# Routing pipeline of a fused gated cross-attention and MoE kernel: deeper running-count buffer, row-store and layer-norm ordering, later first gather, reordered list build

A Trainium2 kernel in raw Bass, reviewed for correctness before it was run.

## The reference

~~~python
import numpy as np
import jax
import jax.numpy as jnp
def _softmax(x, axis=-1):
    return jax.nn.softmax(x, axis=axis)
def _gelu(x):
    return jax.nn.gelu(x, approximate=True)
def _silu(x):
    return jax.nn.silu(x)
def _sigmoid(x):
    return jax.nn.sigmoid(x)
def _layernorm(x, axis=-1, eps=1e-05):
    m = jnp.mean(x, axis=axis, keepdims=True)
    v = jnp.var(x, axis=axis, keepdims=True)
    return (x - m) / jnp.sqrt(v + eps)
def _scatter_add(tgt, idx, src, axis=0):
    return tgt.at[idx].add(src)
def _segment_sum(src, seg, n):
    return jax.ops.segment_sum(src, seg, n)
kernel_name = 'mk_flamingo_gated_d1_seqx_r4_f1c723'
def setup_inputs(seed: int=0):
    np.random.seed(seed)
    _w = jnp.asarray
    def _rec_inputs():
        import jax
        import jax.numpy as jnp
        _rk = jax.random.key(seed)
        x = 7.22e-05 + 1 * jax.random.normal(jax.random.fold_in(_rk, 1), (4, 512, 512), jnp.float32)
        _lenS = 512 - jax.random.randint(jax.random.fold_in(_rk, 7), (4,), 0, max(1, 512 // 4) + 1, jnp.int32)
        _lenS2 = 512 - jax.random.randint(jax.random.fold_in(_rk, 8), (4,), 0, max(1, 512 // 4) + 1, jnp.int32)
        _ctx_1024P = jax.random.normal(jax.random.fold_in(_rk, 11), (4, 16, 256), jnp.float32)
        _ctx_1024c = jax.random.dirichlet(jax.random.fold_in(_rk, 511), 0.3 * jnp.ones((16,), jnp.float32), (4, 512))
        _ctx_1024t = jnp.einsum('bsk,bkd->bsd', _ctx_1024c, _ctx_1024P)
        _ctx_1024t = _ctx_1024t * jax.lax.rsqrt(jnp.mean(jnp.square(_ctx_1024t)) + 1e-12) * 0.953939
        ctx_1024 = 2.81802e-05 + 1.00001 * (_ctx_1024t + 0.3 * jax.random.normal(jax.random.fold_in(_rk, 611), (4, 512, 256), jnp.float32))
        _g = jax.random.normal(jax.random.fold_in(_rk, 9001), (2, 1), jnp.float32)
        _g = jnp.sign(_g) * jnp.maximum(jnp.abs(_g), 1.0) + (_g == 0) * 1.0
        g_xattn = _g[0]
        g_ffn = _g[1]
        return (x, ctx_1024, g_xattn, g_ffn)
    x, ctx_1024, g_xattn, g_ffn = _rec_inputs()
    def _L0_xattn_setup():
        import jax, jax.numpy as jnp
        import numpy as np
        key = jax.random.key(seed)
        ks = jax.random.split(key, 6)
        B, L, N, C, D = (8, 128, 512, 256, 128)
        return {'teacher_logits': jax.random.normal(ks[0], (B, L, N), dtype=jnp.float32), 'teacher_features': jax.random.normal(ks[1], (B, N, C), dtype=jnp.float32), 'Wq': jax.random.normal(ks[2], (D, C), dtype=jnp.float32) * (1.0 / np.sqrt(C)), 'bq': jnp.zeros((D,), dtype=jnp.float32), 'Wk': jax.random.normal(ks[3], (D, C), dtype=jnp.float32) * (1.0 / np.sqrt(C)), 'bk': jnp.zeros((D,), dtype=jnp.float32)}
    _L0_xattn_all = _L0_xattn_setup()
    _L0_xattn_in = {k: v for k, v in _L0_xattn_all.items() if k in ('Wq', 'bq', 'Wk', 'bk')}
    del _L0_xattn_all
    def _L0_ffn_setup():
        import jax, jax.numpy as jnp
        import numpy as np
        H = 512
        F = 352
        E = 64
        TOP_K = 6
        CAP = 128
        SCALE = 1.0
        F_SH = 2 * F
        B, S = (1, 512)
        key = jax.random.key(seed)
        ks = jax.random.split(key, 8)
        s = 0.02
        return {'hidden_states': jax.random.normal(ks[0], (B, S, H), jnp.float32), 'gate_w': jax.random.normal(ks[1], (E, H), jnp.float32) * s, 'w_gate': jax.random.normal(ks[2], (E, H, F), jnp.float32) * s, 'w_up': jax.random.normal(ks[3], (E, H, F), jnp.float32) * s, 'w_down': jax.random.normal(ks[4], (E, F, H), jnp.float32) * s, 'sh_gate': jax.random.normal(ks[5], (F_SH, H), jnp.float32) * s, 'sh_up': jax.random.normal(ks[6], (F_SH, H), jnp.float32) * s, 'sh_down': jax.random.normal(ks[7], (H, F_SH), jnp.float32) * s}
    _L0_ffn_all = _L0_ffn_setup()
    _L0_ffn_in = {k: v for k, v in _L0_ffn_all.items() if k in ('gate_w', 'w_gate', 'w_up', 'w_down', 'sh_gate', 'sh_up', 'sh_down')}
    del _L0_ffn_all
    return {'x': x, 'ctx_1024': ctx_1024, 'g_xattn': g_xattn, 'g_ffn': g_ffn, 'L0_xattn_Wq': _L0_xattn_in['Wq'], 'L0_xattn_bq': _L0_xattn_in['bq'], 'L0_xattn_Wk': _L0_xattn_in['Wk'], 'L0_xattn_bk': _L0_xattn_in['bk'], 'L0_ffn_gate_w': _L0_ffn_in['gate_w'], 'L0_ffn_w_gate': _L0_ffn_in['w_gate'], 'L0_ffn_w_up': _L0_ffn_in['w_up'], 'L0_ffn_w_down': _L0_ffn_in['w_down'], 'L0_ffn_sh_gate': _L0_ffn_in['sh_gate'], 'L0_ffn_sh_up': _L0_ffn_in['sh_up'], 'L0_ffn_sh_down': _L0_ffn_in['sh_down']}
def reference(x, ctx_1024, g_xattn, g_ffn, L0_xattn_Wq, L0_xattn_bq, L0_xattn_Wk, L0_xattn_bk, L0_ffn_gate_w, L0_ffn_w_gate, L0_ffn_w_up, L0_ffn_w_down, L0_ffn_sh_gate, L0_ffn_sh_up, L0_ffn_sh_down):
    import jax
    import jax.numpy as jnp
    def _L0_xattn_ref(teacher_logits, teacher_features, Wq, bq, Wk, bk):
        import jax, jax.numpy as jnp
        import numpy as np
        query = jnp.einsum('bnc,dc->bnd', teacher_features, Wq) + bq
        key = jnp.einsum('bnc,dc->bnd', teacher_features, Wk) + bk
        energy = jnp.einsum('bnd,bmd->bnm', query, key)
        attention = jax.nn.softmax(energy, axis=-1)
        x_m = jnp.einsum('bln,bmn->blm', teacher_logits, attention)
        return x_m
    def _L0_ffn_ref(hidden_states, gate_w, w_gate, w_up, w_down, sh_gate, sh_up, sh_down):
        import jax, jax.numpy as jnp
        import numpy as np
        H = 512
        F = 352
        E = 64
        TOP_K = 6
        CAP = 128
        SCALE = 1.0
        F_SH = 2 * F
        B, S = (1, 512)
        b, s, _ = hidden_states.shape
        x = hidden_states.reshape(-1, H)
        T = x.shape[0]
        logits = x.astype(jnp.float32) @ gate_w.astype(jnp.float32).T
        scores = jax.nn.softmax(logits, axis=-1)
        topk_w, topk_idx = jax.lax.top_k(scores, TOP_K)
        topk_w = topk_w * SCALE
        eid = topk_idx.reshape(-1)
        x_exp = jnp.repeat(x, TOP_K, axis=0)
        order = jnp.argsort(eid)
        eid_s = eid[order]
        counts = jnp.bincount(eid, length=E)
        starts = jnp.cumsum(counts) - counts
        pos = jnp.arange(T * TOP_K) - starts[eid_s]
        valid = pos < CAP
        pos_c = jnp.where(valid, pos, CAP)
        buf = jnp.zeros((E, CAP + 1, H), x.dtype).at[eid_s, pos_c].set(x_exp[order])
        g = jax.nn.silu(jnp.einsum('ech,ehf->ecf', buf, w_gate))
        u = jnp.einsum('ech,ehf->ecf', buf, w_up)
        d = jnp.einsum('ecf,efh->ech', g * u, w_down)
        out_s = jnp.where(valid[:, None], d[eid_s, pos_c], 0.0)
        out_exp = jnp.zeros_like(out_s).at[order].set(out_s)
        y = jnp.einsum('tkh,tk->th', out_exp.reshape(T, TOP_K, H), topk_w)
        y = y.astype(x.dtype).reshape(b, s, H)
        gs = jax.nn.silu(hidden_states @ sh_gate.T)
        us = hidden_states @ sh_up.T
        y = y + gs * us @ sh_down.T
        return y
    x = x + jnp.tanh(g_xattn[0]) * _L0_xattn_ref(_layernorm(x, axis=-1), ctx_1024, L0_xattn_Wq, L0_xattn_bq, L0_xattn_Wk, L0_xattn_bk)
    x = x + jnp.tanh(g_ffn[0]) * _L0_ffn_ref(_layernorm(x, axis=-1), L0_ffn_gate_w, L0_ffn_w_gate, L0_ffn_w_up, L0_ffn_w_down, L0_ffn_sh_gate, L0_ffn_sh_up, L0_ffn_sh_down)
    return x
_drawn_inputs = setup_inputs
def setup_inputs(seed=0):
    import zlib
    import numpy as np
    out = dict(_drawn_inputs(seed))
    spreads = {'L0_xattn_bq': (0.0, 0.1), 'L0_xattn_bk': (0.0, 2.0)}
    factors = {'L0_ffn_gate_w': 8.0,
     'L0_ffn_w_gate': 8.0,
     'L0_ffn_w_up': 8.0,
     'L0_ffn_w_down': 8.0,
     'L0_ffn_sh_gate': 8.0,
     'L0_ffn_sh_up': 8.0,
     'L0_ffn_sh_down': 8.0}
    for name, (base, spread) in spreads.items():
        noise = np.random.default_rng([zlib.crc32(name.encode()), seed]).standard_normal(out[name].shape)
        drawn = base * np.exp(spread * noise) if base else spread * noise
        out[name] = jnp.asarray(drawn.astype(out[name].dtype))
    for name, factor in factors.items():
        out[name] = (out[name] * factor).astype(out[name].dtype)
    return out
~~~

## The kernel before

This version failed with a data race:

~~~text
RaceCondition: Single-core race (core 0)
WRITE(run) without proper synchronization with prior op READ(run) which is PE instruction #176, but this WRITE is only synchronized with PE instructions through #174.
Prior Instruction I-2674 :  PE Matmult out=[dt.float32@PS6_set+64:[[512, 128], [1, 64]]] in=[dt.bfloat16@run_set:[[128, 128], [1, 64]], dt.bfloat16@ones_set:[[128, 128], [1, 128]]] start_tensor_calc=False stop_tensor_calc=True tile_size=(128, 128) tile_position=(0, 0)  update:S[pe_ps]++1
Current Instruction I-8028 : DVE TensorTensor wait:S[dve_mk]>=2 out=[dt.bfloat16@run_set:[[128, 128], [1, 64]]] in=[dt.bfloat16@run_set+64:[[128, 128], [1, 64]], dt.bfloat16@mk_set+64:[[128, 128], [1, 64]]] op=AluOpType.add  update:S[dve_run]++1
~~~

~~~python
import concourse.bass as bass
from concourse import mybir
from contextlib import ExitStack
P = 128
B, L, H, C, D = 4, 512, 512, 256, 128
T = B * L
E, F, TOPK, CAP = 64, 352, 6, 128
NT = T // P
NTB = L // P
FSH = 2 * F
ROW = H + E
GU = 4 * F
WALL = 2 * GU + 3 * H
ROWS = T + P
EPS = 1e-5
FP = mybir.dt.float32
FR = mybir.dt.float32r
I32 = mybir.dt.int32
ALU = mybir.AluOpType
ACT = mybir.ActivationFunctionType
AX = mybir.AxisListType
BF = mybir.dt.bfloat16
U32 = mybir.dt.uint32
SLOTS = E * CAP
ENTRY = 16
NPOS = 4
FOUND = -2.0e38
ABSENT = 3.0e38
FKS = [128, 128, F - 256]
LEAD = 4
LISTS = 3
SLACK = 4
QUOTA = 3
ST_I = 1
RS_DVE = 0
HI0 = 2
HI1 = 2
HI2 = 2
HI3 = 0
LO0 = 2
LO1 = 2
def plan_jobs():
    halves = [("s", t, h) for t in range(NT) for h in range(2)]
    jobs, rest = halves[:2 * LEAD], halves[2 * LEAD:]
    n = len(rest)
    for e in range(E):
        jobs.append(("e", e, 0))
        if rest and (e + 1) * n // (E - 3) > n - len(rest):
            jobs.append(rest.pop(0))
    assert not rest
    return jobs, 2 * LEAD
class Queue:
    def __init__(self, book):
        self.book, self.steps, self.seen = book, [], {}
    def wait(self, *toks):
        for tok in toks:
            if tok is None:
                continue
            name, val = tok
            if self.seen.get(name, 0) < val:
                self.seen[name] = val
                sem = self.book.sem(name)
                self.steps.append(lambda eng, s=sem, v=val: eng.wait_ge(s, v))
    def do(self, fn, tag=None, by=1):
        if tag is None:
            self.steps.append(fn)
            return None
        tok = self.book.tick(tag, by)
        sem = self.book.sem(tag)
        self.steps.append(lambda eng: fn(eng).then_inc(sem, by))
        return tok
    def replay(self, eng):
        for s in self.steps:
            s(eng)
class Book:
    def __init__(self, nc, ctx):
        self.nc, self.ctx, self.sems, self.count = nc, ctx, {}, {}
    def sem(self, name):
        if name not in self.sems:
            self.sems[name] = self.ctx.enter_context(self.nc.semaphore(name))
        return self.sems[name]
    def tick(self, name, by):
        self.count[name] = self.count.get(name, 0) + by
        return (name, self.count[name])
def build(nc, x, ctxt, gx, gf, wq, bq, wk, bk, gw, wg, wu, wd, sg, su, sd, cst, tab0, y, rows, table):
    ctx = ExitStack()
    book = Book(nc, ctx)
    sp, act, pe, dve, pool = (Queue(book) for _ in range(5))
    def sb(stack, name, shape, dt=FP):
        return stack.enter_context(nc.sbuf_tensor(name, shape, dt))
    jobs, lead = plan_jobs()
    NJ = len(jobs)
    ident = sb(ctx, "ident", [P, P])[:, :]
    SWH = [sb(ctx, f"SWH{s}", [P, WALL], FR) for s in range(2)]
    SWL = [sb(ctx, f"SWL{s}", [P, WALL], FR) for s in range(2)]
    RW = [sb(ctx, f"RW{s}", [P, WALL]) for s in range(2)]
    idx = sb(ctx, "idx", [P, E], I32)
    tg2 = sb(ctx, "tg2", [P, 4])
    tgx, tgf = tg2[:, 2:3], tg2[:, 3:4]
    tiny = sb(ctx, "tiny", [P, 64])
    PS = [ctx.enter_context(nc.psum_tensor(f"PS{i}", [P, 512], FP)) for i in range(8)]
    actx = ExitStack()
    xs0 = sb(actx, "xs0", [P, NTB, H])
    cxs = [sb(actx, f"cx{i}", [P, 2, L]) for i in range(2)]
    wqs = sb(actx, "wqs", [P, 2, D])
    wks = sb(actx, "wks", [P, 2, D])
    QT = sb(actx, "QT", [P, L])
    KT = sb(actx, "KT", [P, L])
    At = sb(actx, "At", [P, NTB, L])
    lTh = sb(actx, "lTh", [P, 4, L], FR)
    lTl = sb(actx, "lTl", [P, 4, L], FR)
    ATh = sb(actx, "ATh", [P, 4, L], FR)
    ATl = sb(actx, "ATl", [P, 4, L], FR)
    xs = [xs0, sb(actx, "xs1", [P, NTB, H])]
    bqk = sb(actx, "bqk", [P, 2])
    gws = sb(actx, "gws", [P, 4, E])
    l2T = sb(actx, "l2T", [P, 2, 4, P])
    r2 = sb(actx, "r2", [P, NTB, ROW])
    st = sb(actx, "st", [P, 2, NTB, 6])
    mv = sb(actx, "mv", [P, 2, NTB, 2])
    rs = sb(actx, "rs", [P, 2, 5, NTB])
    sm = sb(actx, "sm", [P, 3, NTB])
    cs = sb(actx, "cs", [P, P + E + NT * ENTRY])
    base, tokc = cs[:, P:P + E], cs[:, P + E:].rearrange("p (t k) -> p t k", k=ENTRY)
    tri = sb(actx, "tri", [P, P], BF)
    ones = sb(actx, "ones", [P, P], BF)
    v8 = sb(actx, "v8", [P, 2, 8])
    mr = sb(actx, "mr", [P, 2, E])
    rt = sb(actx, "rt", [P, 4, 4])
    mk = sb(actx, "mk", [P, 2, E], BF)
    run = sb(actx, "run", [P, 2, E], BF)
    key = sb(actx, "key", [P, 3, E])
    k8 = sb(actx, "k8", [P, 8])
    di = sb(actx, "di", [P, NPOS, 8], I32)
    lnx = sb(actx, "lnx", [P, NTB, H])
    tabs = lnx[0:E, :, :].rearrange("e a (s k) -> e (a s) k", k=ENTRY)
    actx.close()
    WH, WL = [None, None], [None, None]
    NXG = 3
    XG = [sb(ctx, f"XG{i}", [P, ROW]) for i in range(NXG)]
    xTh = [sb(ctx, f"xTh{i}", [P, 512], FR) for i in range(3)]
    xTl = [sb(ctx, f"xTl{i}", [P, 512], FR) for i in range(3)]
    sg_ = [sb(ctx, f"sgl{i}", [P, F]) for i in range(1)]
    hg = [sb(ctx, f"hg{i}", [P, 384]) for i in range(1)]
    hTh = [sb(ctx, f"hTh{i}", [P, 384], FR) for i in range(1)]
    hTl = [sb(ctx, f"hTl{i}", [P, 384], FR) for i in range(1)]
    ob = [sb(ctx, f"ob{i}", [P, H]) for i in range(2)]
    for i in range(2):
        WH[i], WL[i] = sb(ctx, f"WH{i}", [P, WALL], FR), sb(ctx, f"WL{i}", [P, WALL], FR)
    f32 = lambda ap: ap.bitcast(FP)
    dma = lambda q, out, in_, tag, **kw: q.do(lambda g: g.dma_start(out, in_, **kw), tag, 16)
    def load_x(b):
        sp.wait(x_free.get(b - 2), stored.get(b - 2))
        x_in[b] = dma(sp, xs[b % 2][:, :, :], x[b].rearrange("(i p) n -> p i n", p=P), f"in_x{b % 2}")
    def load_ctx(b):
        sp.wait(ctx_free.get(b - 2))
        c_in[b] = dma(sp, cxs[b % 2][:, :, :], ctxt[b].rearrange("(k p) n -> p k n", p=P), f"in_ctx{b % 2}")
    x_in, c_in, x_free, ctx_free, stored = {}, {}, {}, {}, {}
    load_x(0)
    load_ctx(0)
    for o, i in ((wqs, wq), (wks, wk)):
        w_in = dma(sp, o[:, :, :], i.rearrange("(k p) d -> p k d", p=P), "in_w")
    w_in = dma(sp, bqk[:, 0:1], bq, "in_w")
    w_in = dma(sp, bqk[:, 1:2], bk, "in_w")
    cst_in = dma(act, ident, cst[:, 0:P], "in_cst")
    cst_in = dma(act, cs[:, :], cst[:, P:], "in_cst")
    table0 = dma(act, table, tab0, "in_tab")
    g_in = dma(act, tg2[:, 0:1], gx.to_broadcast([P, 1]), "in_g")
    g_in = dma(act, tg2[:, 1:2], gf.to_broadcast([P, 1]), "in_g")
    gw_in = dma(act, gws[:, :, :], gw.rearrange("(p k) e -> p k e", k=4), "in_gw")
    raw_in, raw_free = {}, {}
    def unit(u):
        return slice({"G": 0, "U": GU, "D": 2 * GU}[u], {"G": GU, "U": 2 * GU, "D": WALL}[u])
    def load_raw(n, u):
        t = RW[n % 2]
        sp.wait(*raw_free.get((n - 2, u), ()))
        if n < 2:
            cols = slice(n * F, (n + 1) * F)
            g_, u_, d_ = sg[:, cols], su[:, cols], sd[n * F:(n + 1) * F, :]
        else:
            g_, u_, d_ = wg[n - 2], wu[n - 2], wd[n - 2]
        tag = f"raw{u}{n % 2}"
        if u in "GU":
            src = (g_ if u == "G" else u_).rearrange("(p k) f -> p k f", k=4)
            tok = dma(sp, t[:, unit(u)].rearrange("p (k f) -> p k f", k=4), src, tag)
        else:
            o = 2 * GU
            dma(sp, t[:, o:o + 2 * H].rearrange("p (k n) -> p k n", k=2),
                d_[0:256, :].rearrange("(k p) n -> p k n", p=P), tag)
            tok = dma(sp, t[0:FKS[2], o + 2 * H:o + 3 * H], d_[256:F, :], tag)
        raw_in[n, u] = tok
    load_raw(0, "G")
    load_x(1)
    set_ready, set_freed = {}, {}
    def pieces(u):
        if u in "GU":
            s = unit(u)
            return [(P, s.start, s.stop)]
        o = 2 * GU
        return [(P, o, o + 2 * H), (FKS[2], o + 2 * H, o + 3 * H)]
    def dest(n):
        return (SWH[n], SWL[n]) if n < 2 else (WH[n % 2], WL[n % 2])
    def split_high(q, n, u, what):
        h, _ = dest(n)
        q.wait(raw_in[n, u], *set_freed.get((n - 2, u), ()))
        for np_, a, b in pieces(u):
            if q is act:
                fn = lambda g, np_=np_, a=a, b=b: g.activation(h[0:np_, a:b], RW[n % 2][0:np_, a:b], ACT.Copy)
            else:
                fn = lambda g, np_=np_, a=a, b=b: g.tensor_copy(h[0:np_, a:b], RW[n % 2][0:np_, a:b])
            tok = q.do(fn, what)
        return tok
    def split_low(q, n, u, high, what):
        h, l = dest(n)
        q.wait(raw_in[n, u], *set_freed.get((n - 2, u), ()), high)
        for np_, a, b in pieces(u):
            tok = q.do(lambda g, np_=np_, a=a, b=b: g.tensor_tensor(
                l[0:np_, a:b], RW[n % 2][0:np_, a:b], f32(h[0:np_, a:b]), ALU.subtract), what)
        raw_free[n, u] = (tok,)
        set_ready[n, u] = (high, tok)
    shared_units = [(n, u) for n in range(2) for u in "GUD"]
    shared_high = {}
    def split_shared(hi, lo):
        while hi > len(shared_high) and len(shared_high) < 6:
            n, u = shared_units[len(shared_high)]
            shared_high[n, u] = split_high(act, n, u, "act_wh")
        for n, u in shared_units[len(early_done):lo]:
            split_low(pool, n, u, shared_high[n, u], "pool_wl")
            early.append((2 + n, u))
            early_done.append(1)
    early_done = []
    early = []
    def load_early():
        while early:
            load_raw(*early.pop(0))
    act.wait(g_in)
    tg_ready = act.do(lambda g: g.activation(tg2[:, 2:4], tg2[:, 0:2], ACT.Tanh), "act_tg")
    z = dve.do(lambda g: g.memset(At[:, 0:2, :], 0.0), "dve_z")
    sp.wait(z)
    zero = dma(sp, y[T:ROWS, :], At[:, 0, :], "out_z")
    zero = dma(sp, rows[T:ROWS, 0:H], At[:, 0, :], "out_z")
    zero = dma(sp, rows[T:ROWS, H:ROW], At[:, 1, 0:E], "out_z")
    dve.do(lambda g: g.memset(ones[:, :], 1.0), "dve_c")
    dve.do(lambda g: g.memset(run[:, 0, :], 0.0), "dve_c")
    dve.wait(cst_in)
    tri_ready = dve.do(lambda g: g.tensor_copy(tri[:, :], cs[:, 0:P]), "dve_c")
    nh = pool.do(lambda g: g.memset(rs[:, 0, 3, :], -0.5), "pool_nh")
    nh = pool.do(lambda g: g.memset(rs[:, 1, 3, :], -0.5), "pool_nh")
    ps_free = [() for _ in range(8)]
    def bn(w, src, i):
        return dve.do(lambda g: g.bn_stats(st[:, w, i, :], src[:, i, :]), "dve_st")
    def rstd(w, s, q=None):
        dve.wait(s)
        for i in range(NTB):
            s = dve.do(lambda g, i=i: g.bn_aggr(mv[:, w, i, :], st[:, w, i, :]), "dve_mv")
        ve, r, t = (rs[:, w, k, :] for k in range(3))
        if q is not dve:
            pool.wait(s, nh)
            s = pool.do(lambda g: g.tensor_scalar(ve, mv[:, w, :, 1], EPS, None, ALU.add), "pool_rs")
            pool.wait(s)
            s = pool.do(lambda g: g.tensor_tensor(r, ve, rs[:, w, 3, :], ALU.pow), "pool_rs")
            pool.wait(s)
            s = pool.do(lambda g: g.tensor_tensor(t, r, r, ALU.mult), "pool_rs")
            pool.wait(s)
            s = pool.do(lambda g: g.tensor_tensor(t, t, ve, ALU.mult), "pool_rs")
            pool.wait(s)
            s = pool.do(lambda g: g.tensor_scalar(t, t, -0.5, 1.5, ALU.mult, ALU.add), "pool_rs")
            pool.wait(s)
            s = pool.do(lambda g: g.tensor_tensor(r, r, t, ALU.mult), "pool_rs")
            pool.wait(s)
            s = pool.do(lambda g: g.tensor_tensor(t, mv[:, w, :, 0], r, ALU.mult), "pool_rs")
            pool.wait(s)
            s = pool.do(lambda g: g.tensor_scalar(rs[:, w, 4, :], t, -1.0, None, ALU.mult), "pool_rs")
            return s
        def step(fn):
            dve.wait(step.tok)
            step.tok = dve.do(fn, "dve_rs")
        step.tok = s
        step(lambda g: g.tensor_scalar(ve, mv[:, w, :, 1], EPS, None, ALU.add))
        step(lambda g: g.tensor_scalar(t.bitcast(I32), ve.bitcast(I32), 1, None, ALU.logical_shift_right))
        step(lambda g: g.tensor_scalar(r.bitcast(I32), t.bitcast(I32), -1.0, float(0x5F3759DF), ALU.mult, ALU.add))
        for _ in range(3):
            step(lambda g: g.scalar_tensor_tensor(out=t, in0=r, scalar=-0.5, in1=r, op0=ALU.mult, op1=ALU.mult))
            step(lambda g: g.tensor_tensor(t, t, ve, ALU.mult))
            step(lambda g: g.scalar_tensor_tensor(out=r, in0=t, scalar=1.5, in1=r, op0=ALU.add, op1=ALU.mult))
        step(lambda g: g.scalar_tensor_tensor(out=rs[:, w, 4, :], in0=mv[:, w, :, 0], scalar=-1.0, in1=r,
                                              op0=ALU.mult, op1=ALU.mult))
        return step.tok
    ln_free, ln_done, T_use = {}, {}, [0]
    rs1 = {}
    def stats1(b):
        dve.wait(x_in[b])
        for i in range(NTB):
            s = bn(0, xs[b % 2], i)
        rs1[b] = rstd(0, s)
    def apply1(b):
        act.wait(rs1[b], ln_free.get(b - 1), x_in[b])
        for i in range(NTB):
            ln_done[b, i] = act.do(lambda g, i=i: g.activation(
                lnx[:, i, :], xs[b % 2][:, i, :], ACT.Identity, bias=rs[:, 0, 4, i:i + 1],
                scale=rs[:, 0, 1, i:i + 1]), "act_ln")
    def t_bank(banks=(0, 4, 1, 5)):
        k = banks[T_use[0] % len(banks)]
        T_use[0] += 1
        return k
    lT_ready, xm_done = {}, {}
    def transpose_ln(b, i):
        k = 0
        pe.wait(ln_done[b, i], cst_in, *ps_free[k])
        for c in range(4):
            s = pe.do(lambda g, c=c: g.transpose(PS[k][:, c * P:(c + 1) * P], lnx[:, i, c * P:(c + 1) * P], ident),
                      "pe_tx" if c == 3 else None)
        act.wait(s, xm_done.get((b - 1, i)))
        src = PS[k][:, :].rearrange("p (c m) -> p c m", c=4)
        hi = act.do(lambda g: g.activation(lTh[:, :, i * P:(i + 1) * P], src, ACT.Copy), "act_lT")
        dve.wait(s, hi, xm_done.get((b - 1, i)))
        lo = dve.do(lambda g: g.tensor_tensor(
            lTl[:, :, i * P:(i + 1) * P], src, f32(lTh[:, :, i * P:(i + 1) * P]), ALU.subtract), "dve_lT")
        ps_free[k] = (hi, lo)
        ln_free[b] = s
        lT_ready[b, i] = (hi, lo)
    qk_ready, en_done, at_ready, at_free, AT_ready = {}, {}, {}, {}, {}
    def project(b, which=(0, 1)):
        pe.wait(c_in[b], w_in)
        for k in which:
            w, o = ((wqs, QT), (wks, KT))[k]
            bank = 6 + k
            pe.wait(*ps_free[bank])
            for c in range(2):
                s = pe.do(lambda g, w=w, c=c, bank=bank: g.matmul(PS[bank][:, :], w[:, c, :], cxs[b % 2][:, c, :],
                                                                  start=(c == 0), stop=(c == 1)),
                          "pe_pj" if c == 1 else None)
            act.wait(s, w_in, en_done.get(b - 1))
            t = act.do(lambda g, k=k, o=o, bank=bank: g.activation(o[:, :], PS[bank][:, :], ACT.Identity,
                                                                   bias=bqk[:, k:k + 1]), "act_qk")
            ps_free[bank] = (t,)
        ctx_free[b] = s
        qk_ready[b] = t
    exp_done = {}
    def inverse(b, m):
        dve.wait(exp_done[b, m])
        inv[b, m] = dve.do(lambda g: g.reciprocal(sm[:, 2, m:m + 1], sm[:, 1, m:m + 1]), "dve_rc")
    def normalise(b, m):
        act.wait(inv[b, m])
        at_ready[b, m] = act.do(lambda g: g.activation(At[:, m, :], At[:, m, :], ACT.Copy,
                                                       scale=sm[:, 2, m:m + 1]), "act_at")
    inv, top = {}, {}
    def energy(b, m):
        pe.wait(qk_ready[b])
        bank = 2 + m % 2
        pe.wait(*ps_free[bank])
        s = pe.do(lambda g: g.matmul(PS[bank][:, :], QT[:, m * P:(m + 1) * P], KT[:, :], start=True, stop=True),
                  "pe_en")
        en_done[b] = s
        scored[b, m] = s
    scored = {}
    def maximum(b, m):
        dve.wait(scored[b, m])
        top[b, m] = dve.do(lambda g: g.tensor_reduce(sm[:, 0, m:m + 1], PS[2 + m % 2][:, :], AX.X, ALU.max,
                                                     negate=True), "dve_mx")
    def exponent(b, m):
        act.wait(scored[b, m], top[b, m], at_free.get(b - 1), zero)
        a = act.do(lambda g: g.activation(At[:, m, :], PS[2 + m % 2][:, :], ACT.Exp, bias=sm[:, 0, m:m + 1],
                                          accum_out=sm[:, 1, m:m + 1]), "act_ex")
        ps_free[2 + m % 2] = (a,)
        exp_done[b, m] = a
    def transpose_at(b, tiles=range(NTB)):
        for m in tiles:
            k = (0, 4, 1, 5)[m]
            pe.wait(at_ready[b, m], *ps_free[k])
            for c in range(4):
                fn = lambda g, m=m, c=c, k=k: g.transpose(PS[k][:, c * P:(c + 1) * P],
                                                          At[:, m, c * P:(c + 1) * P], ident)
                s = pe.do(fn, "pe_ta" if c == 3 else None)
            src = PS[k][:, :].rearrange("p (c m) -> p c m", c=4)
            act.wait(s, xm_done.get((b - 1, NTB - 1)))
            hi = act.do(lambda g, m=m, src=src: g.activation(ATh[:, :, m * P:(m + 1) * P], src, ACT.Copy), "act_AT")
            dve.wait(s, hi)
            lo = dve.do(lambda g, m=m, src=src: g.tensor_tensor(
                ATl[:, :, m * P:(m + 1) * P], src, f32(ATh[:, :, m * P:(m + 1) * P]), ALU.subtract), "dve_AT")
            ps_free[k] = (hi, lo)
        at_free[b] = s
        AT_ready[b] = (hi, lo)
    x2_ready, _ = {}, {}
    steps = [[], [], []]
    def follow_up():
        new, old, oldest = ({k: v for k, *v in s} for s in steps)
        if "e" in old:
            inverse(*old["e"])
        if "r" in new:
            route_copy(*new["r"])
        if "e" in new:
            maximum(*new["e"])
        if "e" in old:
            normalise(*old["e"])
        if "e" in new:
            exponent(*new["e"])
        if "r" in new:
            route_top(*new["r"])
            route_mark(*new["r"])
        if "r" in old:
            route_slots(*old["r"])
            if old["r"][0] < B - 1:
                score(*old["r"])
        if "r" in oldest:
            if oldest["r"][0] < B - 1:
                score_row(*oldest["r"])
        steps.insert(0, [])
        steps.pop()
    def mix(b):
        xb = xs[b % 2]
        for i in range(NTB):
            if i + 1 < NTB:
                transpose_ln(b, i + 1)
            follow_up()
            send_slots()
            bank = 4 + i % 2
            pe.wait(*AT_ready[b], *lT_ready[b, i], *ps_free[bank])
            n = 0
            for c in range(4):
                for a, w in ((lTh, ATh), (lTh, ATl), (lTl, ATh)):
                    s = pe.do(lambda g, i=i, c=c, a=a, w=w, bank=bank, n=n: g.matmul(
                        PS[bank][:, :], a[:, c, i * P:(i + 1) * P], w[:, c, :], start=(n == 0), stop=(n == 11)),
                        "pe_xm" if n == 11 else None)
                    n += 1
            xm_done[b, i] = s
            if b:
                route_transpose(b - 1, i)
            if b + 1 < B:
                energy(b + 1, i)
                steps[0].append(("e", b + 1, i))
            if b:
                route_logits(b - 1, i)
                steps[0].append(("r", b - 1, i))
            dve.wait(s, tg_ready)
            t = dve.do(lambda g, i=i, bank=bank: g.scalar_tensor_tensor(
                out=xb[:, i, :], in0=PS[bank][:, :], scalar=tgx, in1=xb[:, i, :], op0=ALU.mult, op1=ALU.add),
                "dve_x2")
            ps_free[bank] = (t,)
            dve.wait(t)
            x2_ready[b] = bn(1, xb, i)
            if i == ST_I and b + 1 < B:
                stats1(b + 1)
        sp.wait(t)
        stored[b] = dma(sp, y[b * L:(b + 1) * L, :].rearrange("(i p) n -> p i n", p=P), xb[:, :, :], f"out_x{b % 2}")
    rowst, key_done, l2_ready, lg_done, t2_done, score_done, tops = {}, {}, {}, {}, {}, {}, {}
    def layer2(b):
        act.wait(rs2[b])
        for i in range(NTB):
            tile = b * NTB + i
            act.wait(rowst.get(tile - NTB), t2_done.get(tile - NTB), x2_ready[b])
            s = act.do(lambda g, i=i: g.activation(
                r2[:, i, 0:H].rearrange("p (k m) -> p k m", k=4),
                xs[b % 2][:, i, :].rearrange("p (m k) -> p k m", k=4), ACT.Identity,
                bias=rs[:, 1, 4, i:i + 1], scale=rs[:, 1, 1, i:i + 1]), "act_n2")
            l2_ready[b, i] = s
        x_free[b] = s
    def lbank(tile):
        return 6 + tile % 2 if tile < NT - NTB else 7
    def route_transpose(b, i):
        tile = b * NTB + i
        k = 1 if b < B - 1 else i % 2
        pe.wait(l2_ready[b, i], *ps_free[k])
        for c in range(4):
            s = pe.do(lambda g, c=c: g.transpose(PS[k][:, c * P:(c + 1) * P], r2[:, i, c * P:(c + 1) * P], ident),
                      "pe_t2" if c == 3 else None)
        t2_done[tile] = s
        act.wait(s, lg_done.get(tile - 2))
        t = act.do(lambda g: g.activation(l2T[:, tile % 2, :, :], PS[k][:, :].rearrange("p (c m) -> p c m", c=4),
                                          ACT.Copy), "act_l2")
        ps_free[k] = (t,)
    def route_logits(b, i):
        tile = b * NTB + i
        bank = lbank(tile)
        pe.wait(("act_l2", book.count["act_l2"]), gw_in, *ps_free[bank])
        for c in range(4):
            s = pe.do(lambda g, c=c: g.matmul(PS[bank][:, 0:E], l2T[:, tile % 2, c, :], gws[:, c, :],
                                              start=(c == 0), stop=(c == 3)), "pe_lg" if c == 3 else None)
        lg_done[tile] = s
    def route_copy(b, i):
        tile = b * NTB + i
        act.wait(lg_done[tile], rowst.get(tile - NTB))
        lg_read[tile] = act.do(lambda g: g.activation(r2[:, i, H:ROW], PS[lbank(tile)][:, 0:E], ACT.Copy), "act_lg")
    def route_top(b, i):
        tile = b * NTB + i
        j = tile % 2
        dve.wait(lg_read[tile], exp_of.get(tile - 2))
        t = dve.do(lambda g: g.max(v8[:, j, :], r2[:, i, H:ROW]), "dve_v8")
        dve.wait(t)
        n = dve.do(lambda g: g.tensor_scalar(rt[:, i, 0:1], v8[:, j, 0:1], -1.0, None, ALU.mult), "dve_nm")
        t = dve.do(lambda g: g.memset(v8[:, j, TOPK:8], ABSENT), "dve_nm")
        tops[tile] = (t, n)
    def route_mark(b, i):
        tile = b * NTB + i
        j = tile % 2
        t, n = tops[tile]
        dve.wait(t, pos_done.get(tile - 2))
        t = dve.do(lambda g: g.match_replace(mr[:, j, :], v8[:, j, :], r2[:, i, H:ROW], FOUND), "dve_mr")
        replaced[tile] = t
        dve.wait(t, run_done.get(tile - 1))
        mask_done[tile] = dve.do(lambda g: g.tensor_scalar(mk[:, j, :], mr[:, j, :], FOUND, None, ALU.is_equal), "dve_mk")
        dve.wait(mask_done[tile])
        run_done[tile] = dve.do(lambda g: g.tensor_tensor(run[:, 1 - j, :], run[:, j, :], mk[:, j, :], ALU.add),
                                "dve_run")
    exp_of, replaced = {}, {}
    def score(b, i):
        tile = b * NTB + i
        sc = r2[:, i, H:ROW]
        act.wait(replaced[tile], tops[tile][1])
        a = act.do(lambda g: g.activation(sc, sc, ACT.Exp, bias=rt[:, i, 0:1], accum_out=rt[:, i, 1:2]), "act_sc")
        exp_of[tile] = a
    def score_row(b, i):
        tile = b * NTB + i
        sc = r2[:, i, H:ROW]
        dve.wait(exp_of[tile])
        t = dve.do(lambda g: g.reciprocal(rt[:, i, 2:3], rt[:, i, 1:2]), "dve_mr")
        dve.wait(t, tg_ready)
        t = dve.do(lambda g: g.tensor_scalar(sc, sc, rt[:, i, 2:3], tgf, ALU.mult, ALU.mult), "dve_sc")
        score_done[tile] = t
        sp.wait(t)
        rowst[tile] = dma(sp, rows[tile * P:(tile + 1) * P, :], r2[:, i, :], f"out_row{i}")
    lg_read, mask_done, run_done, pos_done, dest_done, scattered = {}, {}, {}, {}, {}, {}
    def route_slots(b, i):
        tile = b * NTB + i
        j = tile % 2
        bank = lbank(tile)
        ps = PS[bank][:, E:2 * E]
        pe.wait(mask_done[tile], lg_read[tile], run_done.get(tile - 1), tri_ready)
        pe.do(lambda g, ps=ps, j=j: g.matmul(ps, tri[:, :], mk[:, j, :], start=True, stop=False))
        s = pe.do(lambda g, ps=ps, j=j: g.matmul(ps, ones[:, :], run[:, j, :], start=False, stop=True), "pe_ps")
        ps_done[tile] = s
        dve.wait(s, pos_done.get(tile - 1))
        dve.do(lambda g, ps=ps, j=j: g.scalar_tensor_tensor(
            out=key[:, 0, :], in0=ps, scalar=CAP - 0.5, in1=mk[:, j, :], op0=ALU.is_lt, op1=ALU.mult), "dve_pk")
        t = dve.do(lambda g, ps=ps: g.tensor_tensor(key[:, 1, :], base, ps, ALU.subtract), "dve_pk")
        ps_free[bank] = (t,)
        dve.wait(t, cst_in)
        t = dve.do(lambda g: g.tensor_tensor(key[:, 2, :], key[:, 0, :], key[:, 1, :], ALU.mult), "dve_pk")
        pos_done[tile] = t
        dve.wait(t)
        t = dve.do(lambda g: g.max(k8[:, :], key[:, 2, :]), "dve_pk")
        dve.wait(t, scattered.get(tile - NPOS))
        n = tile % NPOS
        t = dve.do(lambda g, n=n: g.tensor_scalar(di[:, n, 0:TOPK], k8[:, 0:TOPK], -1.0, float(2 * SLOTS),
                                                  ALU.mult, ALU.add), "dve_di")
        pos_done[tile] = t
        unsent.append((tile, t))
    unsent = []
    def send_slots():
        while unsent:
            tile, t = unsent.pop(0)
            n = tile % NPOS
            pool.wait(t, table0, cst_in)
            for k in range(TOPK):
                scattered[tile] = pool.do(lambda g, k=k, n=n, tile=tile: g.indirect_dma_start(
                    out=table, out_offset=bass.IndirectOffsetOnAxis(ap=di[:, n, k:k + 1], axis=0),
                    in_=tokc[:, tile, :], in_offset=None, bounds_check=SLOTS - 1, oob_is_err=False),
                    f"scat{n}", 16)
    ps_done = {}
    rs2 = {}
    load_ctx(1)
    for n in range(2):
        for u in "GUD":
            if n or u != "G":
                load_raw(n, u)
    stats1(0)
    project(0)
    apply1(0)
    transpose_ln(0, 0)
    for i in range(NTB):
        energy(0, i)
        maximum(0, i)
        exponent(0, i)
    for i in range(NTB):
        inverse(0, i)
        normalise(0, i)
    transpose_at(0)
    split_shared(HI0, LO0)
    project(1)
    for b in range(B - 1):
        if b + 2 < B:
            load_ctx(b + 2)
        split_shared(6, 6)
        mix(b)
        rs2[b] = rstd(1, x2_ready[b], dve if RS_DVE else pool)
        apply1(b + 1)
        follow_up()
        transpose_ln(b + 1, 0)
        if b + 2 < B:
            project(b + 2, (0,))
        transpose_at(b + 1, (0, 1))
        follow_up()
        transpose_at(b + 1, (2, 3))
        if b + 2 < B:
            project(b + 2, (1,))
        layer2(b)
        if b + 2 < B:
            load_x(b + 2)
        send_slots()
        load_early()
    load_early()
    last = B - 1
    tail = [lambda: (route_transpose(last, 0), route_transpose(last, 1)),
            lambda: (route_logits(last, 0), route_copy(last, 0), route_top(last, 0), route_mark(last, 0))]
    for i in range(1, NTB):
        tail.append(lambda i=i: (route_slots(last, i - 1), send_slots(), i + 1 < NTB and route_transpose(last, i + 1)))
        tail.append(lambda i=i: (route_logits(last, i), route_copy(last, i), route_top(last, i), route_mark(last, i)))
    tail.append(lambda: (route_slots(last, NTB - 1), send_slots()))
    def one_of_tail():
        if tail:
            tail.pop(0)()
    idx_ready = [None]
    def finish_lists():
        while tail:
            one_of_tail()
        for i in range(NTB):
            score(last, i)
        for i in range(NTB):
            score_row(last, i)
        bank = 7
        sp.wait(*scattered.values())
        tab_in = dma(sp, tabs, table.rearrange("(e s) k -> e s k", e=E), "in_tabs")
        pe.wait(tab_in, *ps_free[bank])
        s = pe.do(lambda g: g.transpose(PS[bank][:, 0:E], tabs[:, :, 0], ident[0:E, 0:E]), "pe_ix")
        dve.wait(s)
        idx_ready[0] = dve.do(lambda g: g.tensor_copy(idx[:, :], PS[bank][:, 0:E]), "dve_ix")
        ps_free[bank] = (idx_ready[0],)
    over_small = [at_free[B - 1], en_done[B - 1], ctx_free[B - 1], x_free[B - 2], stored[B - 2], zero]
    def over_first():
        return [xm_done[B - 1, NTB - 1], x_free[B - 1], stored[B - 1]]
    def over_second():
        return [lg_done[NT - 1], ps_done[NT - 1], score_done[NT - 1], *(rowst[NT - 1 - i] for i in range(NTB)),
                gw_in, cst_in, pos_done[NT - 1], ln_free[B - 1], idx_ready[0], *scattered.values()]
    job_of = {j[1]: n for n, j in enumerate(jobs) if j[0] == "e"}
    srcs = [j for j in jobs if j[2] == 0]
    src_no = [srcs.index((j[0], j[1], 0)) for j in jobs]
    first_use = {s: src_no.index(s) for s in range(len(srcs))}
    last_use = {s: n for n, s in enumerate(src_no)}
    place = [j[1] % 2 if j[0] == "e" else (2, 0, 1)[j[1] % 3] if j[1] < LEAD else 2 for j in srcs]
    dbank = [6 if j[0] == "e" else 6 if j[1] < LEAD else 7 for j in srcs]
    xg_ready, xg_free, xT_ready, xT_free = {}, {}, {}, {}
    gu_done, h_ready, h_T, hT_ready, hT_free, d_done, ob_ready, acc_tok = {}, {}, {}, {}, {}, {}, {}, {}
    acc_chain = [None]
    ob_n = [0]
    d_free = {}
    PS_X, PS_H = 0, 1
    dve.wait(*over_small)
    hg_pad = dve.do(lambda g: g.memset(hg[0][:, F:384], 0.0), "dve_pad")
    def gather(s):
        kind, k = srcs[s][0:2]
        q = pool if kind == "e" else act
        q.wait(*xg_free.get(s - NXG, ()))
        tag = f"xg{s % NXG}" if kind == "e" else f"xh{s % NXG}"
        if kind == "e":
            pool.wait(*over_small, idx_ready[0], *(rowst[NT - 1 - i] for i in range(NTB)), zero)
            xg_ready[s] = pool.do(lambda g: g.indirect_dma_start(
                out=XG[s % NXG][:, :], out_offset=None, in_=rows[:, :],
                in_offset=bass.IndirectOffsetOnAxis(ap=idx[:, k:k + 1], axis=0)), tag, 16)
        else:
            act.wait(*over_small, rowst[k])
            xg_ready[s] = dma(act, XG[s % NXG][:, :], rows[k * P:(k + 1) * P, :], tag)
    def x_transposes(s):
        before = [r for r in range(s) if place[r] == place[s]]
        assert all(last_use[r] < first_use[s] for r in before)
        pe.wait(xg_ready[s], *ps_free[PS_X])
        for c in range(4):
            t = pe.do(lambda g, c=c: g.transpose(PS[PS_X][:, c * P:(c + 1) * P],
                                                 XG[s % NXG][:, c * P:(c + 1) * P], ident),
                      "pe_tg" if c == 3 else None)
        xg_free[s] = (t,)
        act.wait(t, xT_free.get(place[s]))
        hi = act.do(lambda g: g.activation(xTh[place[s]][:, :], PS[PS_X][:, :], ACT.Copy), "act_xT")
        xT_ready[s] = (hi, t)
    def x_low(s):
        hi, t = xT_ready[s]
        dve.wait(t, hi, xT_free.get(place[s]))
        lo = dve.do(lambda g: g.tensor_tensor(xTl[place[s]][:, :], PS[PS_X][:, :], f32(xTh[place[s]][:, :]),
                                              ALU.subtract), "dve_xT")
        ps_free[PS_X] = (hi, lo)
        xT_ready[s] = (hi, lo)
    def wset(n):
        j = jobs[n]
        return j[2] if j[0] == "s" else 2 + j[1]
    def up(n):
        s, w = src_no[n], wset(n)
        wh, wl = dest(w)
        bg, bu = 2 + 2 * (n % 2), 3 + 2 * (n % 2)
        pe.wait(*xT_ready[s], *ps_free[bg], *ps_free[bu], *set_ready[w, "G"], *set_ready[w, "U"])
        h, l = xTh[place[s]], xTl[place[s]]
        k = 0
        for c in range(4):
            for a, w_ in ((h, wh), (h, wl), (l, wh)):
                for bank, o in ((bg, 0), (bu, GU)):
                    k += 1
                    t = pe.do(lambda g, a=a, w_=w_, c=c, bank=bank, o=o, k=k: g.matmul(
                        PS[bank][:, 0:F], a[:, c * P:(c + 1) * P], w_[:, o + c * F:o + (c + 1) * F],
                        start=(k <= 2), stop=(k > 22)), "pe_gu" if k == 24 else None)
        gu_done[n] = t
        if last_use[s] == n:
            xT_free[place[s]] = t
        for u in "GU":
            set_freed[w, u] = (t,)
    def silu(n):
        bg = 2 + 2 * (n % 2)
        act.wait(gu_done[n], h_ready.get(n - 1))
        t = act.do(lambda g: g.activation(sg_[0][:, :], PS[bg][:, 0:F], ACT.Silu), "act_si")
        return t
    def gate(n, si):
        bg, bu = 2 + 2 * (n % 2), 3 + 2 * (n % 2)
        dve.wait(gu_done[n], si, h_T.get(n - 1))
        t = dve.do(lambda g: g.tensor_tensor(hg[0][:, 0:F], PS[bu][:, 0:F], sg_[0][:, :], ALU.mult), "dve_hg")
        h_ready[n] = t
        ps_free[bg] = (t,)
        ps_free[bu] = (t,)
    def h_transposes(n):
        pe.wait(h_ready[n], hg_pad, *ps_free[PS_H])
        for c in range(3):
            t = pe.do(lambda g, c=c: g.transpose(PS[PS_H][:, c * P:(c + 1) * P], hg[0][:, c * P:(c + 1) * P], ident),
                      "pe_th" if c == 2 else None)
        h_T[n] = t
    def h_high(n):
        act.wait(h_T[n], d_done.get(n - 1))
        return act.do(lambda g: g.activation(hTh[0][:, :], PS[PS_H][:, 0:384], ACT.Copy), "act_hT")
    def h_low(n, hi):
        dve.wait(h_T[n], hi, d_done.get(n - 1))
        lo = dve.do(lambda g: g.tensor_tensor(hTl[0][:, :], PS[PS_H][:, 0:384], f32(hTh[0][:, :]),
                                              ALU.subtract), "dve_hT")
        ps_free[PS_H] = (hi, lo)
        hT_ready[n] = (hi, lo)
    def down(n):
        w, s = wset(n), src_no[n]
        wh, wl = dest(w)
        bank = dbank[s]
        first = jobs[n][0] == "e" or jobs[n][2] == 0
        final = jobs[n][0] == "e" or jobs[n][2] == 1
        pe.wait(*hT_ready[n], *set_ready[w, "D"])
        if first:
            pe.wait(*ps_free[bank])
        k = 0
        for c in range(3):
            m = FKS[c]
            o = 2 * GU + c * H
            for a, w_ in ((hTh[0], wh), (hTh[0], wl), (hTl[0], wh)):
                k += 1
                t = pe.do(lambda g, a=a, w_=w_, c=c, m=m, o=o, k=k: g.matmul(
                    PS[bank][:, :], a[0:m, c * P:(c + 1) * P], w_[0:m, o:o + H],
                    start=(k == 1 and first), stop=(k == 9 and final)), "pe_dn" if k == 9 else None)
        d_done[n] = t
        set_freed[w, "D"] = (t,)
    def scale_out(n):
        if not (jobs[n][0] == "e" or jobs[n][2] == 1):
            return
        s = src_no[n]
        i = ob_n[0]
        ob_n[0] += 1
        wcol = XG[s % NXG][:, H + jobs[n][1]:H + jobs[n][1] + 1] if jobs[n][0] == "e" else tgf
        act.wait(d_done[n], acc_tok.get(i - 2), xg_ready[s])
        t = act.do(lambda g: g.activation(ob[i % 2][:, :], PS[dbank[s]][:, :], ACT.Copy, scale=wcol), "act_ob")
        ps_free[dbank[s]] = (t,)
        if jobs[n][0] == "e":
            xg_free[s] = (*xg_free[s], t)
        ob_ready[n] = (i, t)
    def accumulate(n):
        if n not in ob_ready:
            return
        i, t = ob_ready[n]
        pool.wait(t, acc_chain[0], stored[B - 2], stored[B - 1], zero)
        if jobs[n][0] == "e":
            e = jobs[n][1]
            tok = pool.do(lambda g: g.indirect_dma_start(
                out=y[:, :], out_offset=bass.IndirectOffsetOnAxis(ap=idx[:, e:e + 1], axis=0),
                in_=ob[i % 2][:, :], in_offset=None, compute_op=ALU.add), "acc", 16)
        else:
            k = jobs[n][1]
            tok = dma(pool, y[k * P:(k + 1) * P, :], ob[i % 2][:, :], "acc", accum_op=ALU.add)
        acc_chain[0] = tok
        acc_tok[i] = tok
    ahead = [(e, u) for e in range(E) for u in ("G", "U", "D")]
    ahead.sort(key=lambda k: (job_of[k[0]] - (0 if k[1] == "D" else 1), k[0]))
    per_step = QUOTA * E / (NJ - lead)
    def may(e, u, n):
        if e < 2:
            return n >= 1 if e == 0 else idx_ready[0] is not None
        return job_of[e - 2] + (1 if u == "D" else 0) <= n - 1
    def must(e, u, n):
        return n >= job_of[e] - (0 if u == "D" else 1)
    gathered = [0]
    def gather_to(n):
        while gathered[0] < len(srcs) and first_use[gathered[0]] <= n + 2:
            s = gathered[0]
            if srcs[s][0] == "e" and idx_ready[0] is None:
                return
            if s >= NXG and pending(s - NXG):
                return
            gather(s)
            gathered[0] += 1
    def pending(s):
        return last_use[s] not in ob_ready if srcs[s][0] == "e" else s not in xg_free
    gather_to(0)
    x_transposes(0)
    x_low(0)
    send_slots()
    mix(B - 1)
    rs2[B - 1] = rstd(1, x2_ready[B - 1], dve)
    layer2(B - 1)
    follow_up()
    follow_up()
    follow_up()
    send_slots()
    done_units = 0
    for n in range(NJ + 1):
        todo = []
        while ahead and n < NJ:
            e, u = ahead[0]
            if not may(e, u, n):
                assert not must(e, u, n), (e, u, n)
                break
            if not must(e, u, n) and done_units >= per_step * (n - lead + SLACK):
                break
            todo.append(ahead.pop(0))
            done_units += 1
        hi_h = h_high(n - 1) if n >= 1 else None
        if n >= 1:
            h_low(n - 1, hi_h)
        if n < NJ:
            up(n)
        one_of_tail()
        def split(k):
            e, u = k
            if e < 2:
                for q in (act, dve):
                    q.wait(*(over_second() if e else over_first()))
            hi = split_high(act, 2 + e, u, "act_wh")
            split_low(dve, 2 + e, u, hi, "dve_wl")
            if e + 2 < E:
                load_raw(2 + e + 2, u)
        if n == lead - LISTS:
            finish_lists()
        half = (len(todo) * 2 + 2) // 3
        for k in todo[:half]:
            split(k)
        if n < NJ:
            si = silu(n)
            gate(n, si)
        if n + 1 < NJ and first_use[src_no[n + 1]] == n + 1:
            gather_to(n)
            x_transposes(src_no[n + 1])
            x_low(src_no[n + 1])
        one_of_tail()
        if n >= 1:
            down(n - 1)
        if n < NJ:
            h_transposes(n)
        one_of_tail()
        for k in todo[half:]:
            split(k)
        if n >= 1:
            scale_out(n - 1)
        gather_to(n)
        if n >= 1:
            accumulate(n - 1)
    pool.wait(acc_chain[0])
    with nc.Block() as block:
        @block.sync
        def _(g):
            sp.replay(g)
        @block.scalar
        def _(g):
            act.replay(g)
        @block.tensor
        def _(g):
            pe.replay(g)
        @block.vector
        def _(g):
            dve.replay(g)
        @block.gpsimd
        def _(g):
            pool.replay(g)
    ctx.close()
def kernel(x, ctx_1024, g_xattn, g_ffn, L0_xattn_Wq, L0_xattn_bq, L0_xattn_Wk, L0_xattn_bk, L0_ffn_gate_w,
           L0_ffn_w_gate, L0_ffn_w_up, L0_ffn_w_down, L0_ffn_sh_gate, L0_ffn_sh_up, L0_ffn_sh_down):
    import numpy as np
    import concourse.bacc as bacc
    from concourse import mybir as mb
    from concourse.bass_utils import run_bass_kernel_spmd
    nc = bacc.Bacc("TRN2", target_bir_lowering=False, num_devices=1)
    cst = np.zeros((P, 2 * P + E + NT * ENTRY), np.float32)
    cst[:, 0:P] = np.eye(P, dtype=np.float32)
    cst[:, P:2 * P] = np.triu(np.ones((P, P), np.float32), 1)
    cst[:, 2 * P:2 * P + E] = 2 * SLOTS - CAP * np.arange(E)
    for t in range(NT):
        cst[:, 2 * P + E + t * ENTRY:2 * P + E + (t + 1) * ENTRY] = (P * t + np.arange(P))[:, None]
    tab0 = np.zeros((SLOTS, ENTRY), np.float32)
    tab0[:, :] = (T + np.arange(SLOTS) % CAP)[:, None]
    c = np.ascontiguousarray
    arrays = {
        "x": c(x), "ctxt": c(np.transpose(np.asarray(ctx_1024), (0, 2, 1))),
        "gx": c(np.asarray(g_xattn).reshape(1, 1)), "gf": c(np.asarray(g_ffn).reshape(1, 1)),
        "wq": c(np.asarray(L0_xattn_Wq).T), "bq": c(np.asarray(L0_xattn_bq).reshape(D, 1)),
        "wk": c(np.asarray(L0_xattn_Wk).T), "bk": c(np.asarray(L0_xattn_bk).reshape(D, 1)),
        "gw": c(np.asarray(L0_ffn_gate_w).T), "wg": c(L0_ffn_w_gate), "wu": c(L0_ffn_w_up), "wd": c(L0_ffn_w_down),
        "sg": c(np.asarray(L0_ffn_sh_gate).T), "su": c(np.asarray(L0_ffn_sh_up).T),
        "sd": c(np.asarray(L0_ffn_sh_down).T), "cst": cst,
        "tab0": tab0,
    }
    args = [nc.dram_tensor(f"i_{n}", a.shape, mb.dt.from_np(a.dtype), kind="ExternalInput").ap()
            for n, a in arrays.items()]
    y = nc.dram_tensor("o_y", (ROWS, H), FP, kind="ExternalOutput").ap()
    rows = nc.dram_tensor("rows", (ROWS, ROW), FP, kind="Internal").ap()
    table = nc.dram_tensor("table", (SLOTS, ENTRY), FP, kind="Internal").ap()
    build(nc, *args, y, rows, table)
    r = run_bass_kernel_spmd(nc, [{f"i_{n}": a for n, a in arrays.items()}], core_ids=[0])
    return r.results[0]["o_y"][0:T].reshape(B, L, H)
~~~

## The change

The running expert counts get four slots, so the mark stage of a later tile can run ahead of the position matmul that still reads an older count. An extra pipeline step drains the last row store of each batch before the second layer norm rewrites `r2`, and an assert checks this. The first shared-expert source is fetched and transposed inside the last attention mix instead of before it. In the list build, the slot table is read back before the last batch's scores are finished.

~~~diff
--- before.py
+++ after.py
@@ -31,8 +31,9 @@
 LISTS = 3
 SLACK = 4
 QUOTA = 3
 ST_I = 1
+SRC_I = 2
 RS_DVE = 0
 HI0 = 2
 HI1 = 2
 HI2 = 2
@@ -127,9 +128,9 @@
     v8 = sb(actx, "v8", [P, 2, 8])
     mr = sb(actx, "mr", [P, 2, E])
     rt = sb(actx, "rt", [P, 4, 4])
     mk = sb(actx, "mk", [P, 2, E], BF)
-    run = sb(actx, "run", [P, 2, E], BF)
+    run = sb(actx, "run", [P, 4, E], BF)
     key = sb(actx, "key", [P, 3, E])
     k8 = sb(actx, "k8", [P, 8])
     di = sb(actx, "di", [P, NPOS, 8], I32)
     lnx = sb(actx, "lnx", [P, NTB, H])
@@ -406,9 +407,9 @@
             if oldest["r"][0] < B - 1:
                 score_row(*oldest["r"])
         steps.insert(0, [])
         steps.pop()
-    def mix(b):
+    def mix(b, also={}):
         xb = xs[b % 2]
         for i in range(NTB):
             if i + 1 < NTB:
                 transpose_ln(b, i + 1)
@@ -438,8 +439,10 @@
                 "dve_x2")
             ps_free[bank] = (t,)
             dve.wait(t)
             x2_ready[b] = bn(1, xb, i)
+            if i in also:
+                also[i]()
             if i == ST_I and b + 1 < B:
                 stats1(b + 1)
         sp.wait(t)
         stored[b] = dma(sp, y[b * L:(b + 1) * L, :].rearrange("(i p) n -> p i n", p=P), xb[:, :, :], f"out_x{b % 2}")
@@ -447,8 +450,9 @@
     def layer2(b):
         act.wait(rs2[b])
         for i in range(NTB):
             tile = b * NTB + i
+            assert b == 0 or tile - NTB in rowst
             act.wait(rowst.get(tile - NTB), t2_done.get(tile - NTB), x2_ready[b])
             s = act.do(lambda g, i=i: g.activation(
                 r2[:, i, 0:H].rearrange("p (k m) -> p k m", k=4),
                 xs[b % 2][:, i, :].rearrange("p (m k) -> p k m", k=4), ACT.Identity,
@@ -499,9 +503,9 @@
         replaced[tile] = t
         dve.wait(t, run_done.get(tile - 1))
         mask_done[tile] = dve.do(lambda g: g.tensor_scalar(mk[:, j, :], mr[:, j, :], FOUND, None, ALU.is_equal), "dve_mk")
         dve.wait(mask_done[tile])
-        run_done[tile] = dve.do(lambda g: g.tensor_tensor(run[:, 1 - j, :], run[:, j, :], mk[:, j, :], ALU.add),
+        run_done[tile] = dve.do(lambda g: g.tensor_tensor(run[:, (tile + 1) % 4, :], run[:, tile % 4, :], mk[:, j, :], ALU.add),
                                 "dve_run")
     exp_of, replaced = {}, {}
     def score(b, i):
         tile = b * NTB + i
@@ -526,9 +530,9 @@
         bank = lbank(tile)
         ps = PS[bank][:, E:2 * E]
         pe.wait(mask_done[tile], lg_read[tile], run_done.get(tile - 1), tri_ready)
         pe.do(lambda g, ps=ps, j=j: g.matmul(ps, tri[:, :], mk[:, j, :], start=True, stop=False))
-        s = pe.do(lambda g, ps=ps, j=j: g.matmul(ps, ones[:, :], run[:, j, :], start=False, stop=True), "pe_ps")
+        s = pe.do(lambda g, ps=ps, j=j: g.matmul(ps, ones[:, :], run[:, tile % 4, :], start=False, stop=True), "pe_ps")
         ps_done[tile] = s
         dve.wait(s, pos_done.get(tile - 1))
         dve.do(lambda g, ps=ps, j=j: g.scalar_tensor_tensor(
             out=key[:, 0, :], in0=ps, scalar=CAP - 0.5, in1=mk[:, j, :], op0=ALU.is_lt, op1=ALU.mult), "dve_pk")
@@ -592,8 +596,9 @@
         follow_up()
         transpose_at(b + 1, (2, 3))
         if b + 2 < B:
             project(b + 2, (1,))
+        follow_up()
         layer2(b)
         if b + 2 < B:
             load_x(b + 2)
         send_slots()
@@ -612,15 +617,15 @@
     idx_ready = [None]
     def finish_lists():
         while tail:
             one_of_tail()
+        bank = 7
+        sp.wait(*scattered.values())
+        tab_in = dma(sp, tabs, table.rearrange("(e s) k -> e s k", e=E), "in_tabs")
         for i in range(NTB):
             score(last, i)
         for i in range(NTB):
             score_row(last, i)
-        bank = 7
-        sp.wait(*scattered.values())
-        tab_in = dma(sp, tabs, table.rearrange("(e s) k -> e s k", e=E), "in_tabs")
         pe.wait(tab_in, *ps_free[bank])
         s = pe.do(lambda g: g.transpose(PS[bank][:, 0:E], tabs[:, :, 0], ident[0:E, 0:E]), "pe_ix")
         dve.wait(s)
         idx_ready[0] = dve.do(lambda g: g.tensor_copy(idx[:, :], PS[bank][:, 0:E]), "dve_ix")
@@ -795,18 +800,19 @@
             gather(s)
             gathered[0] += 1
     def pending(s):
         return last_use[s] not in ob_ready if srcs[s][0] == "e" else s not in xg_free
-    gather_to(0)
-    x_transposes(0)
-    x_low(0)
     send_slots()
-    mix(B - 1)
+    def first_source():
+        gather_to(0)
+        x_transposes(0)
+        x_low(0)
+    mix(B - 1, {SRC_I: first_source})
     rs2[B - 1] = rstd(1, x2_ready[B - 1], dve)
-    layer2(B - 1)
     follow_up()
     follow_up()
     follow_up()
+    layer2(B - 1)
     send_slots()
     done_units = 0
     for n in range(NJ + 1):
         todo = []
~~~

## The check

The check is the build for the chip, then a run in the instruction-level simulator with its race detector on. The run must end, and the outputs must be finite and agree with the reference within bounds. The ways it can end:

A. it passes
B. a data race: two accesses to the same memory (SBUF, PSUM or DRAM) that nothing orders, a PSUM bank conflict among them
C. a semaphore race: a wait that different increments can meet, or an increment or clear that is not ordered with a wait and can change what the wait sees
D. deadlock or hang: instructions wait on each other for ever, whether the build finds the cycle, the simulator stops, or the run times out
E. NaN or inf turns up in an output or on the way
F. wrong values: finite, but they differ from the reference by more than the check allows
G. a read of memory that was never written or still holds another tile's data, or an access out of bounds
H. the build refuses the kernel: no space, an operand or instruction that the hardware rules do not allow, or a check of the builder such as low-precision accumulation
I. the chip stops the program with an error

## The review, before the run

**Running counts (`run`), the buffer with the known race.** Tile t reads slot t%4 and writes slot (t+1)%4. The PE reads slot t%4 in `route_slots`.
- One `follow_up` traces `route_mark(t+1)` before `route_slots(t)`. With two slots, mark(t+1) therefore overwrote the slot that slots(t) still had to read.
- With four slots, slot t%4 is next written by mark(t+3). That call waits `pos_done.get(tile - 2)`, which is slots(t+1). DVE reached it only after waiting on `pe_ps` of t+1, and PE finishes in order, so t is covered.
- RAW: `pe.wait(mask_done[tile], lg_read[tile], run_done.get(tile - 1), tri_ready)` covers the writer. For tile 0, `tri_ready` (third `dve_c` tick) covers the memset of slot 0. Slots 1 to 3 are written before they are read.
- Across batches and in the tail, mark(12) writes slot 1 (last reader slots(9)) and mark(15) writes slot 0 (last reader slots(12)). Both are covered.
- Values: slot t holds the masks of tiles below t. Counts per partition are at most 16, which is exact in bf16.

**`mk`, two slots.** mark(t) needs slots(t-2), traced one `follow_up` earlier. In the tail, slots precede the next mark. Safe.

**`r2`, the least trusted place.** Tile i of a batch reaches `score_row` three `follow_up` calls after it is appended.
- Tile 0 is done at i=3 of `mix`; tiles 1, 2 and 3 are done in the three calls after it. The third is the added `follow_up()` before `layer2(b)`.
- The assert therefore holds for b=1 and 2. It holds for b=3 because `layer2(B - 1)` now follows all three calls.
- `route_copy` also finds `rowst.get(tile - NTB)` for tiles 4 to 15. `out_row{i}` has one transfer in flight at a time.

**PSUM banks 6 and 7.** slots(i-2) sets `ps_free` before logits(i) takes the same bank. The position matmul waits `lg_read`. `project(b + 2, (0,))` on bank 6 comes after slots(2), and the bank 7 half after slots(3). In the tail, bank 7 alternates logits and slots through `ps_free`.

**First source inside `mix(B - 1)` at i=2.**
- Bank 0 was last used by `transpose_ln(3, 3)` at the start of that trip, and `x_transposes` waits its `ps_free`. No later trip of `mix` writes bank 0.
- XG0 and XG1 lie over `xs0`. `xTh2` and `xTl2` lie over the context buffers, weights and `QT`. `over_small` holds `x_free[2]`, `stored[2]`, `ctx_free[3]` and `en_done[3]`; ACT waits it in `gather` and DVE before the pad memset.
- `gather_to(0)` fetches two sources, and `rowst[0]` and `rowst[1]` exist by then.
- `mix`'s local `t` is untouched by the callback.

**Tail transposes on bank 1, shared with `PS_H`.** A transpose between `h_transposes(n)` and `h_low(n)` would see a stale `ps_free`. There are three tail calls per job. Item 0 runs before `h_transposes(0)`. Item 4, tile 15, runs in the second call of n=1, after `h_low(0)`. Item 2 uses bank 0. Safe.

**List build.** All scatters are traced before `sp.wait(*scattered.values())`. The table read lands in `lnx`, whose last PE reader precedes slots(15) in PE order. The score stores then queue behind it on SP, which costs time only.

**`rt`, `v8`, `l2T`, `di`.**
- `rt` reuse after four tiles is covered by `exp_of.get(tile - 2)`; tiles 14 and 15 rely on waits for 10 and 11 already taken.
- `v8` is DVE only, and DVE's own waits on `dve_v8`, `dve_nm` and `dve_mr` order its accesses.
- `l2T` waits `lg_done` two tiles back.
- `di` waits the scatter four tiles back, and `send_slots` empties the list before each batch.

**Deadlock and semaphores.** Every wait names a token already traced, so the trace order is itself a legal schedule. No new shared semaphore appears.

**Space.** `run` grows by 256 bytes per partition. The total is about 205,000 bytes against about 208 KiB, by the Trainium skill's SBUF page.

**Left open.** The earlier run stopped at tile 1, so later stages of this pipeline have not been exercised. The unordered scatters into disjoint rows of `table` are unchanged.

A 0.81, B 0.08, C 0.02, D 0.02, E 0.01, F 0.03, G 0.01, H 0.02, I 0.00

Forecast: A

## The result

The version passed the check.

## Why

The earlier run decides the first place. In it, a position matmul reads `run` at offset 0 into `PS6` at column 64. That is an even tile, because `lbank` gives bank 6 only to even tiles. The write that raced waits `dve_mk` at 2. Each tile ticks `dve_mk` once, so the writer is tile 1 and the matmul is tile 0's.

One `follow_up` traces `route_mark(*new["r"])` before `route_slots(*old["r"])`. DVE therefore met tile 1's write of slot 0 before its wait on tile 0's `pe_ps`.

Now tile t reads `run[:, tile % 4, :]` and writes `run[:, (tile + 1) % 4, :]`. Slot t%4 is next written by mark(t+3). By then DVE has passed `dve.wait(s, pos_done.get(tile - 1))` in slots(t), which is traced one `follow_up` before even mark(t+2). Three slots would also do by this order (not run).

The slips near it are sharp. If the matmul had kept `run[:, j, :]`, tile 2 would read slot 0, which never holds its counts and which mark(3), traced before slots(2), rewrites with nothing ordering the two: a wrong count and a race again. If the allocation had stayed `[P, 2, E]`, indices 2 and 3 would fall outside it. Both are not run.

The second place is `r2`. In `layer2`, the wait on `rowst.get(tile - NTB)` protects only if that token exists, because `Queue.wait` does `if tok is None: continue`. A tile reaches `score_row` on its third `follow_up`. Tile i=0 gets there in trip 3 of `mix`; i=1, 2 and 3 need three calls after it.

The old loop made two such calls before `layer2(b)`. At b=1 the token for tile 3 was missing, so ACT would rewrite `r2[:, 3, 0:H]` before tile 3's store was queued. The old last batch ran `layer2(B - 1)` before all three calls and so missed tiles 9, 10 and 11. The expected result is rows of the wrong batch in `rows`; this is not run, because the earlier run reports the `run` race instead.

The added `follow_up()` and the moved `layer2(B - 1)` supply the tokens. `assert b == 0 or tile - NTB in rowst` proves it at build time, and the build passed.

The third place is the first source inside `mix(B - 1)`. At i=2, `transpose_ln(b, i + 1)` has used bank 0 for the last time in that mix. `x_transposes` waits `*ps_free[PS_X]`, and no `mix` code writes bank 0 after it. Its buffers lie over phase-one memory, whose last users ACT waits for in `act.wait(*over_small, rowst[k])` and DVE in `dve.wait(*over_small)`.

The fourth is bank 1 in the tail. `h_transposes(n)` does not refresh `ps_free[PS_H]`; `h_low(n)` does, so a routing transpose traced between `h_transposes(n)` and `h_low(n)` would use a stale token. Nine tail items go at three per job. Bank 1 is used by item 0, before `h_transposes(0)`, and by item 4, the second call of n=1, after `h_low(0)`. One call later for item 4 would put it after `h_transposes(1)` and break this (not run).

In `finish_lists`, the table read still follows `sp.wait(*scattered.values())`. Neither the scatters nor the read depends on the last scores, so moving it ahead of them closes no cycle.

The evidence does not show which parts were needed beyond the wider `run`, since no run leaves one out. It also does not show whether the moves save time.

## On a chip

The simulator pass leaves open the six scatters per tile, which nothing orders and which write 64-byte rows of `table`. The Trainium skill's page on DMA bandwidth and descriptors says transfers under 512 bytes make the DMA engine read, modify and write, and nothing shown settles whether neighbouring rows are safe under that.

## The review in hindsight

The forecast was right. The deciding step was "With two slots, mark(t+1) therefore overwrote the slot that slots(t) still had to read", followed by finding the next writer of slot t%4 as mark(t+3). The count of three `follow_up` calls against `score_row` closed the second doubtful place.

The `run` argument rests on `pos_done` of t+1 and is sound; DVE's wait in slots(t) itself already orders the read, a step earlier, so there is one slot to spare, which the review does not mention.

There is one real gap: the review says the assert holds without saying what the old order did. `rowst.get(tile - NTB)` returned `None` for tile 3 at b=1, and `Queue.wait` skips `None`, so the wait vanished silently. That was a second latent fault in the earlier version, readable from the code, and it is the reason the extra `follow_up()` matters.

The space total of about 205,000 bytes was stated without its sum. The build shows only that the buffers fit.

## What to carry to other kernels

When one stage of a software pipeline is traced ahead of an older tile's stage, find the next writer of each slot and check that its engine has already waited on the last reader; the number of slots follows from that order. When waits are looked up with `.get()` and missing tokens are skipped, a wait traced before its producer disappears without an error, so assert that the token exists. A run that stops at its first race says nothing about faults that come later in the same pipeline.
